# A change to a kernel

A Trainium2 kernel in raw Bass. Each change is traced through the code before it is run; then its result is given, and at the end why.

## The inputs

From the reference program:

~~~python
kernel_name = 'mk_flamingo_gated_d2_seqx_r8_9b3e4b'
~~~

The reference program's inputs, by name, type and shape:

~~~text
x: float32 [16, 128, 256]
ctx_2048: float32 [16, 128, 256]
mask_BxS2_if1: int32 [16, 128]
g_xattn: float32 [2]
g_ffn: float32 [2]
L0_xattn_ln_w: float32 [256]
L0_xattn_ln_b: float32 [256]
L0_xattn_wq: float32 [2048, 256]
L0_xattn_wq_scale: float32 []
L0_xattn_q_in_scale: float32 [256]
L0_xattn_wqx: float32 [2048, 256]
L0_xattn_wqx_scale: float32 []
L0_xattn_qx_in_scale: float32 [256]
L0_xattn_wk: float32 [1024, 256]
L0_xattn_wk_scale: float32 []
L0_xattn_k_in_scale: float32 [256]
L0_xattn_wv: float32 [1024, 256]
L0_xattn_wv_scale: float32 []
L0_xattn_v_in_scale: float32 [256]
L0_xattn_w_kv_x: float32 [2048, 256]
L0_xattn_qln_w: float32 [128]
L0_xattn_qln_b: float32 [128]
L0_xattn_kln_w: float32 [128]
L0_xattn_kln_b: float32 [128]
L0_xattn_qxln_w: float32 [128]
L0_xattn_qxln_b: float32 [128]
L0_xattn_kxln_w: float32 [128]
L0_xattn_kxln_b: float32 [128]
L0_xattn_wproj: float32 [256, 4096]
L0_xattn_proj_w_scale: float32 []
L0_xattn_proj_in_scale: float32 []
L0_xattn_proj_smooth: float32 [4096]
L0_ffn_gate_w: float32 [704, 256]
L0_ffn_up_w: float32 [704, 256]
L0_ffn_down_w: float32 [256, 704]
L0_ffn_gate_s: float32 [704]
L0_ffn_up_s: float32 [704]
L0_ffn_down_s: float32 [256]
L1_xattn_w_q: float32 [256, 256]
L1_xattn_w_k: float32 [64, 256]
L1_xattn_w_v: float32 [64, 256]
L1_xattn_w_o: float32 [256, 256]
L1_xattn_b_o: float32 [256]
L1_ffn_w_gate: float32 [256, 8]
L1_ffn_w1: float32 [8, 256, 1024]
L1_ffn_w2: float32 [8, 1024, 256]
~~~

## The kernel

This version passes the check below. Parts that the changes do not touch are left out, as marked.

~~~python
from contextlib import ExitStack
import numpy as np
import concourse.bass as bass
from concourse import mybir
F32 = mybir.dt.float32
FR = mybir.dt.float32r
BF16 = mybir.dt.bfloat16
I32 = mybir.dt.int32
U32 = mybir.dt.uint32
U16 = mybir.dt.uint16
ALU = mybir.AluOpType
ACT = mybir.ActivationFunctionType
AX = mybir.AxisListType.X
NB = 16
S = 128
H = 256
NT = NB * S
EPS = 1e-5
G = 8
N = G * NB
# ... lines 21 to 27 left out
CAP = 256
# ... lines 29 to 32 left out
SC1 = float(1 / np.sqrt(8.0))
# ... lines 34 to 44 left out
        self.sem, self.n = sem, 0
# ... lines 46 to 50 left out
def build(nc, x, xctxT, maskT, maskrow, small, wqT, wqxT, wkT, wvT, wkvT, smooth, wprojT, gateT, upT, downT, downs,
          w1q, w1k, w1v, w1o, bo, wgate, w1, w2, out):
    AT, NSMALL = small_columns()
    ctx = ExitStack()
    with ctx:
        def sem(name):
            return ctx.enter_context(nc.semaphore("s_" + name))
# ... lines 58 to 60 left out
            def sb(name, shape, dt=F32):
                return stack.enter_context(nc.sbuf_tensor(name, shape, dt))
# ... lines 63 to 68 left out
        SS = psum("SS", [128, 512])
        PO = psum("PO", [128, 2, 512])
        PC = psum("PC", [128, 512])
# ... lines 72 to 74 left out
        sb = sbt(ctx)
        X = sb("X", [128, NB, H])
        sm = sb("sm", [128, NSMALL])
        identf = sb("identf", [128, 128])
        identb = sb("identb", [128, 128], BF16)
        negib = sb("negib", [128, 128], BF16)
        with nc.sbuf_tensor("XQ", [128, 2, 2, NT], FR) as XQ:
            pass
        ZX = sb("ZX", [128, 2, 2, NT])
        XF = ZX[:, 0]
        st = sb("st", [128, NB, 6])
        mv = sb("mv", [128, NB, 2])
# ... lines 87 to 92 stand in the diff
            q4, j = divmod(b, 4)
            o = 512 * q4 + 256 * (j % 2)
            return ZX[:, 1, j // 2, o:o + 256]
        xr = rows(X)
        s_act, s_dve, s_pool = sem("act"), sem("dve"), sem("pool")
        acs, vs, ps = Steps(s_act), Steps(s_dve), Steps(s_pool)
        def newton(e, own, v, y, w, last=None):
            for r in range(3):
                e.tensor_tensor(w, y, y, ALU.mult).then_inc(*own.up())
                e.wait_ge(*own.at())
                if own is vs:
                    e.scalar_tensor_tensor(out=w, in0=w, scalar=-0.5, in1=v, op0=ALU.mult, op1=ALU.mult).then_inc(*own.up())
                    e.wait_ge(*own.at())
                    e.scalar_tensor_tensor(out=y, in0=w, scalar=1.5, in1=y, op0=ALU.add, op1=ALU.mult).then_inc(*own.up())
# ... lines 107 to 110 left out
                e.tensor_scalar(w, w, -0.5, 1.5, ALU.mult, ALU.add).then_inc(*own.up())
                e.wait_ge(*own.at())
                if r == 2 and last is not None:
# ... lines 114 to 117 left out
        def guess(v, val, y, signal=None):
            v.tensor_scalar(y.bitcast(U32), val.bitcast(U32), 1, None, ALU.logical_shift_right).then_inc(*vs.up())
            v.wait_ge(*vs.at())
            i = v.tensor_scalar(y.bitcast(I32), y.bitcast(I32), -1.0, float(MAGIC), ALU.mult, ALU.add)
            if signal is not None:
# ... lines 123 to 126 left out
        def moments(v, src, bs):
            for b in bs:
                v.bn_stats(st[:, b, :], src(b)).then_inc(*vs.up())
            v.wait_ge(*vs.at())
            for b in bs:
                v.bn_aggr(mv[:, b, :], st[:, b, :]).then_inc(*vs.up())
            v.wait_ge(*vs.at())
        def root_guess(v, bs, signal=None):
            r = slice(bs[0], bs[-1] + 1)
            v.tensor_scalar(rt[:, 0, r], mv[:, r, 1], EPS, None, ALU.add).then_inc(*vs.up())
            v.wait_ge(*vs.at())
            guess(v, rt[:, 0, r], rt[:, 1, r], signal)
        def root_rounds(e, own, bs, last=None):
            r = slice(bs[0], bs[-1] + 1)
            newton(e, own, rt[:, 0, r], rt[:, 1, r], rt[:, 2, r], last)
        def scaled(v, src, dst, bs, signal=None):
            for b in bs:
                i = v.tensor_scalar(dst(b), src(b), mv[:, b, 0:1], rt[:, 1, b:b + 1], ALU.subtract, ALU.mult)
            if signal is not None:
                i.then_inc(signal, 1)
            else:
                i.then_inc(*vs.up())
        s_x = [sem(f"x{i}") for i in range(4)]
        s_small, s_ident, s_identb, s_th, s_cx = (sem(n) for n in ("small", "ident", "identb", "th", "cx"))
        s_lguess, s_lroot = sem("lguess"), sem("lroot")
        s_lnorm = sem("lnorm")
        att0 = ExitStack()
        sb = sbt(att0)
        XB = sb("XB", [128, 2, 2, NT], BF16)
        CH = sb("CH", [128, 2, NT], FR)
        CL = sb("CL", [128, 2, NT], FR)
# ... lines 158 to 162 left out
        WH0 = sb("WH0", [128, 2, 768], FR)
        WL0 = sb("WL0", [128, 2, 768], FR)
        early = ExitStack()
        sb = sbt(early)
# ... lines 167 to 169 left out
        sb = sbt(att0)
        PH1 = sb("PH1", [128, 4, H], FR)
        PLo1 = sb("PLo1", [128, 4, H], FR)
# ... lines 173 to 179 left out
        WH = [WH0, sb("WH1", [128, 2, 768], FR)]
        WL = [WL0, sb("WL1", [128, 2, 768], FR)]
        W3 = [sb(f"W3{i}", [128, 2, 3, 256], BF16) for i in range(2)]
        PH = [sb("PH0", [128, 4, H], FR), PH1]
        PLo = [sb("PLo0", [128, 4, H], FR), PLo1]
# ... lines 185 to 193 left out
        Y = sb("Y", [128, 512], BF16)
        M = sb("M", [128, 512], BF16)
        RB = [sb(f"RB{i}", [128, 512], BF16) for i in range(2)]
        RT = sb("RT", [128, 512], FR)
# ... lines 198 to 204 stand in the diff
        quads = [range(4 * q4, 4 * q4 + 4) for q4 in range(4)]
        s_zm, s_zroot, s_zv = (sem(n) for n in ("zm", "zroot", "zv"))
        s_qturn, s_lnt, s_qm, s_qs, s_q = (sem(n) for n in ("qturn", "lnt", "qm", "qs", "q"))
        s_c, s_ch, s_ctx = (sem(n) for n in ("c", "ch", "ctx"))
# ... lines 209 to 214 left out
        s_S, s_mx, s_ST, s_ex, s_LO, s_y0, s_ys, s_rb, s_T2, s_rt, s_C, s_add = (
            sem(n) for n in ("S", "mx", "ST", "ex", "LO", "y0", "ys", "rb", "T2", "rt", "C", "add"))
# ... lines 217 to 250 left out
        def sp_proj_weights(sp, g):
            sp.wait_ge(s_w3, 2 * g + 2)
            sp.wait_ge(s_wl, 2 * g + 2)
            for part in range(2):
                r0 = 2048 * part + 256 * g
                sp.dma_start(WR[:, 512 * part:512 * part + 512].rearrange("p (c n) -> p c n", c=2),
                             wprojT[r0:r0 + 256, :].rearrange("(c p) n -> p c n", p=128)).then_inc(s_w, 16)
        def sp_smooth(sp, g):
# ... lines 259 to 262 left out
            for part in range(2):
                r0 = 2048 * part + 256 * g
                sp.dma_start(RSM[g % 2][:, :, 1 - part, :],
                             rsm_d[0:1, r0:r0 + 256].rearrange("a (j d) -> a j d", j=2).broadcast_to([128, 2, 128])).then_inc(
# ... lines 267 to 272 left out
        def sp_attention_0(sp):
            xv = x.rearrange("b p h -> p b h")
            for i in range(4):
                sp.dma_start(X[:, 4 * i:4 * i + 4, :], xv[:, 4 * i:4 * i + 4, :]).then_inc(s_x[i], 16)
# ... lines 277 to 307 left out
        def pe_proj(pe, i):
            g, b = divmod(i, NB)
            wh, wl, wb = WH[g % 2], WL[g % 2], W3[g % 2]
            bs = slice(S * b, S * b + S)
# ... lines 312 to 355 left out
        def pe_scores(pe, i):
            q, k = high(QT[i % 2][:]), high(KT[i % 2][:])
            if i:
                pe.wait_ge(s_ex, i)
# ... lines 360 to 375 left out
        def pe_weigh(pe, i):
            p, v = PP[i % 2], (V[i % 7], VR1[i % 4])
            pe.wait_ge(s_vq, i + 1)
            if i == N - 1:
                pe.wait_ge(s_ex, N)
            if i:
                pe.wait_ge(s_y0, i)
# ... lines 383 to 386 left out
        def pe_turn(pe, i):
            pe.wait_ge(s_rb, i + 1)
            if i:
                pe.wait_ge(s_add, i)
# ... lines 391 to 403 left out
        def pe_turn_z(pe, q4):
            pe.wait_ge(s_lnorm, q4 + 1)
# ... lines 406 to 436 left out
        def act_quad_turned(a, q4):
            for c, bank in ((0, B1), (1, B2)):
# ... lines 439 to 441 left out
                a.activation(LNT[:, c], bank[:], ACT.Identity, bias=col("ln_b", c), scale=col("ln_w", c)).then_inc(s_lnt, 1)
        def act_quad_scale(a, q4, n):
# ... lines 444 to 453 left out
            a.activation(QM[i % 2][:], LNT[:, c], ACT.Abs, scale=scq[:, k, c:c + 1]).then_inc(s_qm, 1)
        def act_context(a, i):
            q4, c = divmod(i, 2)
            a.wait_ge(s_c, 16 * (i + 1))
            a.activation(CH[:, c, 512 * q4:512 * q4 + 512], CR[:], ACT.Copy).then_inc(s_ch, 1)
# ... lines 459 to 464 left out
        def act_weights_upper(a, g, c):
# ... lines 466 to 468 left out
            a.activation(WH[g % 2][:, c], raws(g)[c][:, 0:768], ACT.Copy).then_inc(s_wh, 1)
        def act_weights_proj(a, g):
# ... lines 471 to 475 left out
            a.activation(PH[g % 2][:].rearrange("p c n -> p (c n)"), WR[:], ACT.Copy).then_inc(s_ph, 1)
# ... lines 477 to 492 left out
        def act_expo(a, i):
            a.wait_ge(s_ST, i + 1)
            a.activation(PP[i % 2], SS[:], ACT.Exp, scale=SC0).then_inc(s_ex, 1)
        def act_turned(a, i):
            a.wait_ge(s_T2, i + 1)
            a.activation(RT[:], PT, ACT.Copy).then_inc(s_rt, 1)
        def act_copy_square(a, i):
# ... lines 500 to 508 left out
            a.activation(V[i % 7][:, :, 0:128], PA[:, 512:1024].rearrange("p (z d) -> p z d", d=128)[:, ::3, :],
                         ACT.Copy).then_inc(s_vev, 1)
        def act_turn_z(a, q4):
            for c, bank in ((0, B1), (1, B2)):
                a.wait_ge(s_tz, 2 * q4 + c + 1)
                a.activation(XF[:, c, 512 * q4:512 * q4 + 512], bank[:], ACT.Copy).then_inc(s_xf, 1)
# ... lines 515 to 560 left out
        def dve_quad_round(v, q4, n):
# ... lines 562 to 566 left out
            v.scalar_tensor_tensor(out=s_[:], in0=m[:], scalar=QMIN, in1=y[:], op0=ALU.max, op1=ALU.add).then_inc(*vs.up())
# ... lines 568 to 816 left out
        sb = sbt(ctx)
# ... lines 818 to 827 left out
        sb = sbt(kv_stack)
        K6 = sb("K6", [128, G, NT], BF16)
        VS = sb("VS", [128, NB, G, 9])
        ones1 = sb("ones1", [128, 128], BF16)
        MS = sb("MS", [128, NB, 128], BF16)
        mcf = sb("mcf", [128, NB])
        BO = sb("BO", [128, H])
        qsc = nc.dram_tensor("qsc", [3, H, NT], BF16, kind="Internal").ap()
        ksc = nc.dram_tensor("ksc", [3, 64, NT], BF16, kind="Internal").ap()
        QPART = (0, 0, 1, 0, 2, 1)
        KPART = (0, 1, 0, 2, 0, 1)
        NP = len(QPART)
        ffn0 = ExitStack()
        sb = sbt(ffn0)
# ... lines 842 to 873 left out
        s_qst = [sem(f"qst{i}") for i in range(4)]
        def layer_root_count(layer, q4):
            return 3 * (layer - 1) + q4 + 1
        def layer_norm_count(layer, q4):
            return 4 * (layer - 1) + q4 + 1
        def after_attention_0(e):
            e.wait_ge(s_add, N)
            e.wait_ge(s_xf, 6)
        def sp_feed_forward_0(sp):
# ... lines 883 to 888 left out
            sp.dma_start(DS[:], downs.broadcast_to([128, H])).then_inc(s_fd, 16)
# ... lines 890 to 894 left out
            sp.dma_start(mrow, maskrow.broadcast_to([128, NT])).then_inc(s_row, 16)
            sp.dma_start(mcol[:], maskT).then_inc(s_row, 16)
            sp.dma_start(BO[:], bo.broadcast_to([128, H])).then_inc(s_row, 16)
# ... lines 898 to 907 left out
            for half in range(2):
                sp.dma_start(K6[64 * half + 48:64 * half + 49, :, :].rearrange("o g (b t) -> o (g b) t", t=128),
                             ones1[:]).then_inc(s_kg, 16)
                for z in range(NP):
                    r0 = 64 * half + 8 * z
                    sp.dma_start(K6[r0:r0 + 8, :, :], ksc[KPART[z]].rearrange("(g d) t -> d g t", d=8)).then_inc(s_kg, 16)
# ... lines 914 to 962 left out
        def pe_last_turn(pe):
            pe.wait_ge(s_lnorm, layer_norm_count(1, 3))
# ... lines 965 to 968 left out
        def pe_query_turn(pe, q4):
            pe.wait_ge(s_lnorm, layer_norm_count(2, q4))
# ... lines 971 to 1012 left out
        def act_parts(a, q4):
            q = slice(512 * q4, 512 * q4 + 512)
            a.wait_ge(s_xf, 2 * q4 + 2)
            a.activation(XH[:, :, q], XF[:, :, q], ACT.Copy).then_inc(s_xh, 1)
        def act_silu(a, q4, n):
# ... lines 1018 to 1022 left out
            a.activation(SG[i % 2][0:m, :], bank[i % 2][0][0:m, :], ACT.Silu,
                         scale=sm[0:m, AT["gate_s"] + n:AT["gate_s"] + n + 1]).then_inc(s_silu, 1)
        def act_keys_values(a, q4):
# ... lines 1026 to 1029 left out
            a.activation(ks[:, 0, :], PAh[0][0:64, :], ACT.Copy).then_inc(s_ka, 1)
            a.wait_ge(s_kr, q4 + 1)
            a.activation(ks[:, 1, :], RK, ACT.Copy).then_inc(s_ka, 1)
            a.wait_ge(s_kv, q4 + 1)
            a.activation(VS[:, 4 * q4:4 * q4 + 4, :, 0:8], PAh[1][:, 0:256].rearrange("p (b g d) -> p b g d", g=G, d=8),
                         ACT.Copy).then_inc(s_kvr, 1)
        def act_last_turn(a):
            for c, ps_ in ((0, B1), (1, B2)):
                a.wait_ge(s_tz, 6 + c + 1)
                a.activation(XF[:, c, 1536:2048], ps_[:], ACT.Copy).then_inc(s_xf, 1)
            act_parts(a, 3)
        def act_query_turn(a, q4):
            for c, ps_ in enumerate((B1[:], B2[:]) if q4 == 3 else PAh):
# ... lines 1043 to 1046 left out
                a.activation(XF[:, c, 512 * q4:512 * q4 + 512], ps_, ACT.Copy).then_inc(s_qxt, 1)
        def act_query_proj(a, q4):
# ... lines 1049 to 1052 left out
            if q4 >= 2:
                a.wait_ge(s_qst[q4 - 2], 32)
            for ti, ps_ in enumerate((SS[:], POa) if q4 == 3 else PAh):
                a.wait_ge(s_qp, 2 * q4 + ti + 1)
                a.activation(qs[:, ti, 0, :], ps_, ACT.Copy).then_inc(s_qpa, 1)
                a.wait_ge(s_qr, 2 * q4 + ti + 1)
                a.activation(qs[:, ti, 1, :], RQ[ti], ACT.Copy).then_inc(s_qpa, 1)
        def act_feed_forward_0(a):
            after_attention_0(a)
            a.wait_ge(s_f, 32)
            for n in range(2):
                a.activation(GH[:, n], GR[:, n], ACT.Copy).then_inc(s_gh, 1)
# ... lines 1065 to 1080 left out
        def dve_parts(v, q4):
            q = slice(512 * q4, 512 * q4 + 512)
            v.wait_ge(s_xh, q4 + 1)
            v.tensor_tensor(XL[:, :, q], XF[:, :, q], XH[:, :, q], ALU.subtract).then_inc(s_xld, 1)
# ... lines 1085 to 1094 left out
        def dve_keys_values(v, q4):
# ... lines 1096 to 1099 left out
            v.tensor_tensor(RK, PAh[0][0:64, :], ks[:, 0, :], ALU.subtract).then_inc(s_kr, 1)
            v.wait_ge(s_ka, 2 * q4 + 2)
            v.tensor_tensor(ks[:, 2, :], RK, ks[:, 1, :], ALU.subtract).then_inc(s_kl, 1)
        def dve_masks(v):
# ... lines 1104 to 1109 left out
            v.tensor_tensor(MS[:], mrf.rearrange("p (b m) -> p b m", m=128),
                            caus[:].unsqueeze(1).broadcast_to([128, NB, 128]), ALU.add).then_inc(*vs.up())
            v.tensor_copy(mcf[:], mcol[:]).then_inc(*vs.up())
# ... lines 1113 to 1115 left out
        def dve_layer_root(v, layer, q4, own):
            bs = range(4 * q4, 4 * q4 + 4)
            moments(v, xr, bs)
            if own:
                root_guess(v, bs)
                root_rounds(v, vs, bs)
            else:
                root_guess(v, bs, s_lguess)
        def dve_layer_scale(v, layer, q4, own):
            if not own:
                v.wait_ge(s_lroot, layer_root_count(layer, q4))
            scaled(v, xr, z_of, range(4 * q4, 4 * q4 + 4), s_lnorm)
        def dve_down(v, q4):
            for j in range(4):
                b = 4 * q4 + j
                v.wait_ge(s_down, b + 1)
                v.tensor_tensor(X[:, b, :], (B1, B2)[b % 2][:, 0:H], X[:, b, :], ALU.add).then_inc(s_fx, 1)
            v.wait_ge(s_fx, 4 * q4 + 4)
        def dve_query_proj(v, q4):
            qs = QS2[q4 % 2]
            for ti, ps_ in enumerate((SS[:], POa) if q4 == 3 else PAh):
                v.wait_ge(s_qpa, 4 * q4 + 2 * ti + 1)
                v.tensor_tensor(RQ[ti], ps_, qs[:, ti, 0, :], ALU.subtract).then_inc(s_qr, 1)
                v.wait_ge(s_qpa, 4 * q4 + 2 * ti + 2)
                v.tensor_tensor(qs[:, ti, 2, :], RQ[ti], qs[:, ti, 1, :], ALU.subtract).then_inc(s_ql, 1)
        def dve_feed_forward_0(v):
            after_attention_0(v)
            v.wait_ge(s_gh, 1)
            v.tensor_tensor(GL[:, 0], GR[:, 0], GH[:, 0], ALU.subtract).then_inc(s_gl0, 1)
# ... lines 1145 to 1149 left out
            v.tensor_tensor(DW[:, 0:5, :], DW[:, 0:5, :], DS[:].unsqueeze(1).broadcast_to([128, 5, H]), ALU.mult)
# ... lines 1151 to 1174 left out
        def pool_query_stores(p, q4):
            for ti in range(2):
                p.wait_ge(s_ql, 2 * q4 + ti + 1)
                p.dma_start(qsc[:, 128 * ti:128 * ti + 128, 512 * q4:512 * q4 + 512].rearrange("a f t -> f a t"),
                            QS2[q4 % 2][:, ti]).then_inc(s_qst[q4], 16)
        def pool_parts(p, q4):
            q = slice(512 * q4, 512 * q4 + 512)
            p.wait_ge(s_xh, q4 + 1)
            p.tensor_tensor(XL[:, :, q], XF[:, :, q], XH[:, :, q], ALU.subtract).then_inc(s_xlp, 1)
        def pool_layer_root(p, layer, q4):
            p.wait_ge(s_lguess, layer_root_count(layer, q4))
            root_rounds(p, ps, range(4 * q4, 4 * q4 + 4), s_lroot)
        def pool_feed_forward_0(p):
            after_attention_0(p)
            p.wait_ge(s_gh, 2)
            p.tensor_tensor(GL[:, 1], GR[:, 1], GH[:, 1], ALU.subtract).then_inc(s_gl1, 1)
            pool_parts(p, 1)
            p.memset(VS[:, :, :, 8:9], 1.0).then_inc(s_vone, 1)
# ... lines 1193 to 1198 left out
            pool_layer_root(p, 2, 0)
            pool_layer_root(p, 2, 1)
            pool_query_stores(p, 0)
            pool_layer_root(p, 2, 2)
# ... lines 1203 to 1206 left out
        sb = sbt(att1)
        Q6 = sb("Q6", [128, 16, NT], BF16)
        WO = sb("WO", [128, 2, H])
        WG = sb("WG", [128, 2, E])
# ... lines 1211 to 1221 stand in the diff
        trif = ti[:].bitcast(F32)
        OT = [B1, B2]
        TR = [SS, PC]
        STB = PO[:].rearrange("p a n -> p (a n)")
# ... lines 1226 to 1239 stand in the diff
        def heads_at(i):
            b, d = divmod(i, 4)
            return b, 2 * d, slice(128 * b, 128 * b + 128)
        def after_feed_forward_0(e):
            e.wait_ge(s_ql, 8)
        def sp_next_rows(sp, k):
            sp.wait_ge(s_lnorm, 8 + k + 1)
            for b in next_bs[k]:
                sp.dma_start(zrow[128 * b:128 * b + 128, :], z_of(b)).then_inc(s_zr, 16)
        def sp_maxima(sp, b):
            sp.wait_ge(s_mte, b + 1)
# ... lines 1251 to 1273 stand in the diff
                                 trif.unsqueeze(1).broadcast_to([128, NT * H // 128 // 128, 128])).then_inc(s_z, 16)
                if n - 2 in NEXT:
                    sp_next_rows(sp, NEXT[n - 2])
        def pe_raw(pe, i):
            b, g0, tok_ = heads_at(i)
            if i == 0:
                pe.wait_ge(s_mask, 1)
                pe.wait_ge(s_kg, 16 * 2 * (NP + 1))
            else:
                pe.wait_ge(s_mx, N + i)
            if i % 16 == 0:
                pe.wait_ge(s_qg[b // 4], 16 * 2 * NP)
            for half in range(2):
                pe.matmul(PAh[half], identb[:], MS[:, b, :].unsqueeze(1).broadcast_to([128, 4, 128]), start=True, stop=False)
            for n in range(8):
                half, g2, pp = n // 4, n // 2 % 2, n % 2
                r = slice(64 * half, 64 * half + 8)
                t = pe.matmul(PA[:, 128 * n:128 * n + 128], Q6[r, 2 * (g0 + g2) + pp, tok_], K6[r, g0 + g2, tok_],
                              start=False, stop=n % 4 == 3)
            t.then_inc(s_S, 1)
        def pe_max_turn(pe, b):
# ... lines 1295 to 1302 stand in the diff
        def pe_shifted_1(pe, i):
            b, g0, tok_ = heads_at(i)
            if i % 4 == 0:
                pe.wait_ge(s_mr[b % 2], 32 * (b // 2 + 1))
            if i:
                pe.wait_ge(s_ex, N + i)
            for half in range(2):
                r = slice(64 * half, 64 * half + 8 * NP + 1)
                for g2 in range(2):
                    g = g0 + g2
                    o = 512 * half + 256 * g2
                    t = pe.matmul(STB[:, o:o + 256], K6[r, g, tok_], Q6[r, 2 * g:2 * g + 2, tok_], start=True, stop=True)
            t.then_inc(s_ST, 1)
# ... lines 1316 to 1356 stand in the diff
        def pe_out_proj(pe, b):
            pe.wait_ge(s_oe, b + 1)
            if b == 0:
                pe.wait_ge(s_wog, 32)
            if b >= 5:
                pe.wait_ge(s_lg, b - 4)
            for c in range(2):
                t = pe.matmul(PC[:, 0:H], AOT[:, c, :], WO[:, c, :], start=c == 0, stop=c == 1)
# ... lines 1365 to 1367 left out
        def pe_next_turn(pe, b):
            if b >= 12:
                pe.wait_ge(s_lnorm, 8 + 3 + (b == 15) + 1)
                pe.wait_ge(s_mx, N + N1)
                pe.wait_ge(s_ex, N + N1)
# ... lines 1373 to 1380 stand in the diff
        def pe_logits(pe, b):
            pe.wait_ge(s_xt, b + 1)
            if b <= 10:
                pe.wait_ge(s_y0, N + 2 * b + 12)
            for c in range(2):
                t = pe.matmul(next_bank(b)[:, 256:256 + E], XF[:, c, 128 * b:128 * b + 128], WG[:, c, :], start=c == 0, stop=c == 1)
# ... lines 1387 to 1417 stand in the diff
                pe_logits(pe, b)
        def act_max_turned(a, b):
            a.wait_ge(s_mt, b + 1)
            if b >= 2:
                a.wait_ge(s_mr[b % 2], 32 * (b // 2))
            a.activation(MT[b % 2][:], SS[0:32, 256:384], ACT.Copy).then_inc(s_mte, 1)
        def act_expo_1(a, i):
            b = i // 4
            if i == 0:
# ... lines 1427 to 1441 stand in the diff
                a.wait_ge(s_T2, N + u - 1)
            a.activation(OTS[u % 2][:], OT[u % 2][:], ACT.Copy).then_inc(s_rt, 1)
        def act_out_turn(a, b):
            a.wait_ge(s_ot1, b + 1)
            if b:
                a.wait_ge(s_C, N + b)
            a.activation(AOT[:].rearrange("p c n -> p (c n)"), SS[:, 0:256], ACT.Copy).then_inc(s_oe, 1)
        def act_next_turn(a, b):
            a.wait_ge(s_nt, b + 1)
            a.activation(XF[:, :, 128 * b:128 * b + 128], next_bank(b)[:, 0:256].rearrange("p (c n) -> p c n", c=2),
# ... lines 1452 to 1474 stand in the diff
            b, d = divmod(i, 4)
            v.wait_ge(s_S, N + i + 1)
            if d == 0 and b >= 2:
                v.wait_ge(s_mt, b - 1)
            v.tensor_reduce(mxb[b % 2][:].rearrange("p (h a) -> p h a", h=2)[:, :, 4 * d:4 * d + 4],
# ... lines 1480 to 1490 stand in the diff
            if hb == 0 and b >= 2:
                v.wait_ge(s_ot1, b - 1)
            o = AO[b % 2][:, 128 * hb:128 * hb + 128].rearrange("p (g j d) -> p j g d", j=4, d=8)
            v.tensor_tensor(o, t4[:, :, :, 0:8], rl[:].unsqueeze(3).broadcast_to([128, 4, 4, 8]), ALU.mult).then_inc(s_y0, 1)
        def dve_residual_1(v, b):
            v.wait_ge(s_C, N + b + 1)
            v.wait_ge(s_xb, b + 1)
            v.scalar_tensor_tensor(out=X[:, b, :], in0=PC[:, 0:H], scalar=th[:, 1:2], in1=X[:, b, :], op0=ALU.mult,
                                   op1=ALU.add).then_inc(s_add, 1)
        def dve_logits(v, b):
# ... lines 1501 to 1517 stand in the diff
            v.tensor_copy(tri[:], trif).then_inc(s_rcd, 1)
            for n_, dst in enumerate((order[:], bcol[:], pcol[:], spare[:].rearrange("p e z -> p (e z)"))):
                v.wait_ge(s_rcp, n_ + 2)
# ... lines 1521 to 1550 stand in the diff
            if b == 0:
                p.wait_ge(s_kvr, 4)
# ... lines 1553 to 1574 stand in the diff
            p.affine_select(out=trif, in_=trif, compare_op=ALU.is_gt, fill=0.0, base=0, pattern=[[1, 128]],
                            channel_multiplier=-1).then_inc(s_rcp, 1)
            for n_, (n, base, step, cm) in enumerate(((E, E, -1, 0), (NB, 0, 1, 0), (1, 0, 1, 1), (2 * E, NT, 128, 1))):
                p.wait_ge(s_rcd, n_ + 1)
                p.iota(ti[:, 0:n], pattern=[[step, n]], base=base, channel_multiplier=cm).then_inc(s_rcp, 1)
            p.wait_ge(s_rcd, 5)
# ... lines 1581 to 1601 stand in the diff
        sb = sbt(moe)
        slots = sb("slots", [128, CAP], BF16)
        si = sb("si", [128, CAP], I32)
# ... lines 1605 to 1614 left out
        W2 = [sb(f"W2{i}", [128, 8, H]) for i in range(2)]
        D = [sb(f"D{i}", [128, 2, H]) for i in range(2)]
        DH, DL = ([sb(f"DT{n}{i}", [128, 2, CAP], FR) for i in range(2)] for n in "HL")
        W1H, W1L = ([sb(f"W1{n}{i}", [128, 2, FF], FR) for i in range(2)] for n in "HL")
        W2H, W2L = ([sb(f"W2{n}{i}", [128, 8, H], FR) for i in range(2)] for n in "HL")
        HF = [sb(f"HF{i}", [128, 2, CAP]) for i in range(2)]
        HH, HL = (sb(f"HT{n}", [128, 8, CAP], FR) for n in "HL")
        EO = [sb(f"EO{i}", [128, 2, H]) for i in range(2)]
        GA = XF.rearrange("p c t -> p (c t)").rearrange("p (b h) -> p b h", h=H)
# ... lines 1624 to 1634 left out
        def bc(ap):
            return ap.unsqueeze(2).broadcast_to([128, NB, E])
        def be(ap):
            return ap.unsqueeze(1).broadcast_to([128, NB, E])
        def after_attention_1(e):
            e.wait_ge(s_lg, NB)
# ... lines 1641 to 1648 left out
        def sp_experts(sp):
# ... lines 1650 to 1659 left out
            for q4 in range(4):
                sp.wait_ge(s_fx, F16 + E + q4 + 1)
                sp.dma_start(ov[:, 4 * q4:4 * q4 + 4, :], X[:, 4 * q4:4 * q4 + 4, :]).then_inc(s_out, 16)
# ... lines 1663 to 1676 left out
        def pe_tokens_turn(pe, x_):
            i = x_ % 2
            pe.wait_ge(s_d[i], 32 * (x_ // 2 + 1))
            if x_:
                pe.wait_ge(s_lg, F16 + x_)
            for c in range(2):
                for s2 in range(2):
                    t = pe.transpose(POa[:, 256 * c + 128 * s2:256 * c + 128 * s2 + 128], D[i][:, s2, 128 * c:128 * c + 128],
                                     identf[:])
            t.then_inc(s_nt, 1)
        def pe_hidden_1(pe, x_, f2):
            i, n = x_ % 2, 4 * x_ + f2
            ps_ = (SS, B1)[n % 2]
            if f2 == 0:
                pe.wait_ge(s_wl, F16 + 2 * x_ + 2)
                pe.wait_ge(s_lg, F16 + x_ + 1)
            if n >= 2:
                pe.wait_ge(s_silu, F24 + n - 1)
            for z in range(2):
                ff = slice(256 * f2 + 128 * z, 256 * f2 + 128 * z + 128)
# ... lines 1697 to 1724 left out
        def act_split_w(a, x_):
            i = x_ % 2
            a.wait_ge(s_e[i], 32 * (x_ // 2 + 1))
            for z in range(2):
# ... lines 1729 to 1731 left out
                a.activation(W1H[i][:].rearrange("p c n -> p (c n)")[:, s_], W1[i][:].rearrange("p c n -> p (c n)")[:, s_],
                             ACT.Copy).then_inc(s_wh, 1)
            for z in range(2):
# ... lines 1735 to 1737 left out
                a.activation(W2H[i][:].rearrange("p c n -> p (c n)")[:, s_], W2[i][:].rearrange("p c n -> p (c n)")[:, s_],
                             ACT.Copy).then_inc(s_wh, 1)
        def act_tokens(a, x_):
# ... lines 1741 to 1743 left out
            a.activation(DH[x_ % 2][:].rearrange("p c s -> p (c s)"), POa, ACT.Copy).then_inc(s_xt, 1)
        def act_gelu(a, x_, f2):
# ... lines 1746 to 1754 left out
            a.activation(HH[:, 2 * f2:2 * f2 + 2, :].rearrange("p f s -> p (f s)"), hf, ACT.Copy).then_inc(s_hi, 1)
        def act_experts(a):
            after_attention_1(a)
            a.wait_ge(s_sub, 1)
            a.activation(L2[:], LG[:], ACT.Exp).then_inc(s_exp, 1)
# ... lines 1760 to 1767 left out
        def dve_routing(v):
            v.tensor_reduce(MX, LG[:], AX, ALU.max).then_inc(*vs.up())
            v.wait_ge(*vs.at())
            v.tensor_tensor(LG[:], LG[:], bc(MX), ALU.subtract).then_inc(s_sub, 1)
# ... lines 1772 to 1785 left out
            v.tensor_reduce(LOC, OH[:], AX, ALU.add).then_inc(*vs.up())
# ... lines 1787 to 1791 left out
            for z in range(2):
# ... lines 1793 to 1795 left out
                v.scalar_tensor_tensor(out=TI[:, :, z], in0=w[:, 0:E], scalar=128.0, in1=TU[:, :, z], op0=ALU.mult,
                                       op1=ALU.add).then_inc(*vs.up())
# ... lines 1798 to 1801 left out
            v.tensor_tensor(TI[:], TI[:], spare[:], ALU.add).then_inc(*vs.up())
            v.wait_ge(*vs.at())
            v.tensor_tensor(TI[:], TI[:], TU[:], ALU.subtract).then_inc(*vs.up())
# ... lines 1805 to 1807 left out
            v.tensor_reduce(SUM, L2[:], AX, ALU.add).then_inc(*vs.up())
# ... lines 1809 to 1815 left out
        def dve_split_w(v, x_):
# ... lines 1817 to 1819 left out
            for z in range(2):
                h, l, r = (w[i][:].rearrange("p c n -> p (c n)")[:, 1024 * z:1024 * z + 1024] for w in (W1H, W1L, W1))
                v.wait_ge(s_wh, F16 + 4 * x_ + z + 1)
                v.tensor_tensor(l, r, h, ALU.subtract).then_inc(s_wl, 1)
        def dve_tokens(v, x_):
# ... lines 1825 to 1828 left out
            v.tensor_tensor(DL[i][:].rearrange("p c s -> p (c s)"), POa, DH[i][:].rearrange("p c s -> p (c s)"),
                            ALU.subtract).then_inc(s_lg, 1)
        def dve_hidden_lower(v, x_, f2):
# ... lines 1832 to 1836 left out
            v.tensor_tensor(hl, HF[n % 2][:].rearrange("p f s -> p (f s)"), hh, ALU.subtract).then_inc(s_hd, 1)
        def dve_output(v, x_):
# ... lines 1839 to 1843 left out
            v.tensor_copy(EO[i][:, 1, :], PC[:, 0:H]).then_inc(s_fx, 1)
# ... lines 1845 to 1873 left out
        def pool_split_w(p, x_):
# ... lines 1875 to 1877 left out
            for z in range(2):
                h, l, r = (w[i][:].rearrange("p c n -> p (c n)")[:, 1024 * z:1024 * z + 1024] for w in (W2H, W2L, W2))
                p.wait_ge(s_wh, F16 + 4 * x_ + z + 3)
                p.tensor_tensor(l, r, h, ALU.subtract).then_inc(s_w3, 1)
# ... lines 1882 to 1939 left out
def lay_out(a):
# ... lines 1941 to 1949 left out
    p0, p1 = "L0_xattn_", "L1_xattn_"
# ... lines 1951 to 1983 left out
~~~

## The check

Each version is built for the chip and then run in the instruction-level simulator with its race detector on. The run must end, and the outputs must be finite and agree with the reference within bounds. A version can fail by a data race, a semaphore race, a deadlock, NaN or inf, wrong values, a read of memory that it has not written, or a refusal by the build. The simulator fills memory that was never written with NaN and refuses most reads of bytes that still belong to an earlier tile.

## Change 1, to the kernel above

~~~diff
--- before.py
+++ after.py
@@ -87,6 +87,7 @@
         rt = sb("rt", [128, 3, NB])
         th = sb("th", [128, 4])
         cx = sb("cx", [128, 1])
+        half = sb("half", [128, 12])
         def col(name, i=0):
             return sm[:, AT[name] + i:AT[name] + i + 1]
         def z_of(b):
@@ -198,7 +199,6 @@
         mx = [sb(f"mx{i}", [128, 4], BF16) for i in range(2)]
         vv = [sb(f"vv{i}", [128, 12]) for i in range(2)]
         yy = [sb(f"yy{i}", [128, 12]) for i in range(2)]
-        half = sb("half", [128, 12])
         kinds = ("s_q", "s_qx", "s_k", "s_v")
         scales = ("wqs", "wqxs", "wks", "wvs")
         xc = xctxT.rearrange("(c p) t -> p c t", p=128)
@@ -1211,11 +1211,12 @@
         AO = [sb(f"AO{i}", [128, H]) for i in range(2)]
         AOT = sb("AOT", [128, 2, 128])
         rl = sb("rl", [128, 4, 4])
-        VPH, VPL = ([sb(f"VP{n}{i}", [128, 8, 128], FR) for i in range(2)] for n in "HL")
+        VP = [sb(f"VP{i}", [128, 8, 128], FR) for i in range(2)]
+        sel = sb("sel", [128, 4, 9])
         OTS = [sb(f"OTS{i}", [128, 512]) for i in range(2)]
         PH1 = [sb(f"PE1{i}", [128, 2, 512], FR) for i in range(2)]
         PL1 = [sb(f"PL1{i}", [128, 2, 512], FR) for i in range(2)]
-        P1 = [sb(f"P1{i}", [128, 1024]) for i in range(2)]
+        P1 = [sb(f"P1{i}", [128, 1024]) for i in range(3)]
         mxb = [sb(f"mxb{i}", [128, 32], BF16) for i in range(2)]
         MT = [sb(f"MT{i}", [32, 128], BF16) for i in range(2)]
         ti = sb("ti", [128, 128], I32)
@@ -1226,14 +1227,14 @@
         N1 = NB * 4
         s_wog = sem("wog")
         s_qg = [sem(f"qg{i}") for i in range(4)]
-        s_sel, s_ot1, s_oe = (sem(n) for n in ("sel", "ot1", "oe"))
+        s_sel, s_selm, s_ot1, s_oe = (sem(n) for n in ("sel", "selm", "ot1", "oe"))
         s_vpz, s_vp, s_up1, s_lo1, s_lo2, s_xb = (sem(n) for n in ("vpz", "vp", "up1", "lo1", "lo2", "xb"))
         s_mt, s_mte = sem("mt"), sem("mte")
         s_mr = [sem("mr0"), sem("mr1")]
         s_nt, s_xt, s_lgp, s_lg, s_zr = (sem(n) for n in ("nt", "xt", "lgp", "lg", "zr"))
         s_rcp, s_rcd, s_z = sem("rcp"), sem("rcd"), sem("z")
         next_bs = [range(0, 4), range(4, 8), range(8, 12), range(12, 15), range(15, 16)]
-        NEXT = {28: 0, 44: 1, 60: 2, 72: 3, 76: 4}
+        NEXT = {31: 0, 47: 1, 63: 2, 75: 3, 79: 4}
         def every(n, k, first, limit):
             i = (n - first) // k
             return i if n >= first and (n - first) % k == 0 and i < limit else None
@@ -1251,23 +1252,28 @@
             for half in range(2):
                 sp.dma_start(Q6[64 * half + 48:64 * half + 49, :, 128 * b:128 * b + 128],
                              MT[b % 2][16 * half:16 * half + 16, :]).then_inc(s_mr[b % 2], 16)
+        def sp_queries(sp, q4, half):
+            if half == 0:
+                sp.wait_ge(s_qst[q4], 32)
+            for z in range(NP):
+                r0 = 64 * half + 8 * z
+                src = qsc[QPART[z]].rearrange("(a h d) t -> h d a t", h=2, d=8)[half]
+                sp.dma_start(Q6[r0:r0 + 8, :, 512 * q4:512 * q4 + 512], src[:, :, 512 * q4:512 * q4 + 512]).then_inc(
+                    s_qg[q4], 16)
         def sp_attention_1(sp):
             sp.wait_ge(s_down, 16)
             sp.dma_start(WO[:], w1o.rearrange("(c p) n -> p c n", p=128)).then_inc(s_wog, 16)
             sp.dma_start(WG[:], wgate.rearrange("(c p) n -> p c n", p=128)).then_inc(s_wog, 16)
             sp.wait_ge(s_mask, 1)
-            for q4 in range(4):
-                sp.wait_ge(s_qst[q4], 32)
+            for q4 in range(2):
                 for half in range(2):
-                    for z in range(NP):
-                        r0 = 64 * half + 8 * z
-                        src = qsc[QPART[z]].rearrange("(a h d) t -> h d a t", h=2, d=8)[half]
-                        sp.dma_start(Q6[r0:r0 + 8, :, 512 * q4:512 * q4 + 512], src[:, :, 512 * q4:512 * q4 + 512]).then_inc(
-                            s_qg[q4], 16)
-            for n in range(N1 + 17):
+                    sp_queries(sp, q4, half)
+            for n in range(N1 + 18):
                 b = every(n, 4, 5, NB)
                 if b is not None:
                     sp_maxima(sp, b)
+                    if b < 4:
+                        sp_queries(sp, 2 + b // 2, b % 2)
                 if n == 40:
                     sp.wait_ge(s_rcp, 6)
                     sp.dma_start(eout[0:NT, :].rearrange("(p r) h -> p (r h)", p=128).rearrange("p (n f) -> p n f", f=128),
@@ -1295,8 +1301,6 @@
             pe.wait_ge(s_mx, N + 4 * b + 4)
             if b:
                 pe.wait_ge(s_mte, b)
-            if b >= 2:
-                pe.wait_ge(s_y0, N + 2 * b - 3)
             if b >= 3:
                 pe.wait_ge(s_oe, b - 2)
             pe.matmul(SS[0:32, 256:384], mxb[b % 2][:], negib[:], start=True, stop=True).then_inc(s_mt, 1)
@@ -1316,41 +1320,42 @@
         def pe_weigh_1(pe, i):
             b, g0, tok_ = heads_at(i)
             u = i // 2
-            vh, vl = (w[b % 2][:].rearrange("p g n -> p (g n)") for w in (VPH, VPL))
+            vp = VP[b % 2][:].rearrange("p g n -> p (g n)")
             if i % 4 == 0:
                 pe.wait_ge(s_vp, 2 * b + 2)
             if u >= 2 and i % 2 == 0:
                 pe.wait_ge(s_rt, N + u - 1)
+            pe.wait_ge(s_lo1, i + 1)
             for g2 in range(2):
                 g = g0 + g2
                 o = 128 * g - 32 * (g % 4)
                 n = slice(256 * g2, 256 * g2 + 256)
-                pe.wait_ge(s_lo2 if g2 else s_lo1, i + 1)
-                pe.matmul(OT[u % 2][:], vh[:, o:o + 128], PH1[i % 2][:, :, n], start=g % 4 == 0, stop=False)
-                pe.matmul(OT[u % 2][:], vl[:, o:o + 128], PH1[i % 2][:, :, n], start=False, stop=False)
-                t = pe.matmul(OT[u % 2][:], vh[:, o:o + 128], PL1[i % 2][:, :, n], start=False, stop=g % 4 == 3)
+                if g2:
+                    pe.wait_ge(s_lo2, i + 1)
+                pe.matmul(OT[u % 2][:], vp[:, o:o + 128], PH1[i % 2][:, :, n], start=g % 4 == 0, stop=False)
+                t = pe.matmul(OT[u % 2][:], vp[:, o:o + 128], PL1[i % 2][:, :, n], start=False, stop=g % 4 == 3)
             t.then_inc(s_LO, 1)
         def pe_turn_1(pe, u):
             b = u // 2
+            if u == 0:
+                pe.wait_ge(s_selm, 1)
             pe.wait_ge(s_rt, N + u + 1)
             if u % 2 == 0:
-                pe.wait_ge(s_mte, min(b + 2, NB))
+                pe.wait_ge(s_mte, min(b + 3, NB))
                 if b:
                     pe.wait_ge(s_oe, b)
             if u % 2 and b:
                 pe.wait_ge(s_add, N + b)
             if u % 2 and b >= 5:
                 pe.wait_ge(s_xt, b - 4)
-            if u % 2 and b >= 6:
-                pe.wait_ge(s_lg, b - 5)
             for j in range(4):
                 pp, half = divmod(j, 2)
                 o = 256 * half + 128 * pp
-                t = pe.transpose(TR[u % 2][:, 128 * j:128 * j + 128], OTS[u % 2][:, o:o + 128], identf[:])
+                t = pe.matmul(TR[u % 2][:, 36 * j:36 * j + 36], OTS[u % 2][:, o:o + 128], sel[:].rearrange("p g c -> p (g c)"),
+                              start=True, stop=True)
             t.then_inc(s_T2, 1)
         def pe_out_turn(pe, b):
             pe.wait_ge(s_y0, N + 2 * b + 2)
-            pe.wait_ge(s_mte, min(b + 3, NB))
             for c in range(2):
                 t = pe.transpose(SS[:, 128 * c:128 * c + 128], AO[b % 2][:, 128 * c:128 * c + 128], identf[:])
             t.then_inc(s_ot1, 1)
@@ -1373,8 +1378,6 @@
             else:
                 pe.wait_ge(s_lnorm, 8 + b // 4 + 1)
                 pe.wait_ge(s_add, N + b + 5)
-                if b:
-                    pe.wait_ge(s_lg, b)
             for c in range(2):
                 t = pe.transpose(next_bank(b)[:, 128 * c:128 * c + 128], z_of(b)[:, 128 * c:128 * c + 128], identf[:])
             t.then_inc(s_nt, 1)
@@ -1387,31 +1390,31 @@
             t.then_inc(s_lgp, 1)
         def pe_attention_1(pe):
             after_feed_forward_0(pe)
-            for n in range(N1 + 17):
-                b = every(n, 4, 33, NB - 4)
-                if b is not None:
-                    pe_next_turn(pe, b)
-                b = every(n, 4, 15, NB)
-                if b is not None:
-                    pe_out_turn(pe, b)
-                u = every(n, 2, 12, 2 * NB)
-                if u is not None:
-                    pe_turn_1(pe, u)
+            for n in range(N1 + 18):
+                if 0 <= n - 8 < N1:
+                    pe_shifted_1(pe, n - 8)
                 b = every(n, 4, 5, NB)
                 if b is not None:
                     pe_max_turn(pe, b)
-                if 0 <= n - 7 < N1:
-                    pe_shifted_1(pe, n - 7)
-                b = every(n, 4, 35, NB - 4)
+                if n < N1:
+                    pe_raw(pe, n)
+                if 0 <= n - 10 < N1:
+                    pe_weigh_1(pe, n - 10)
+                b = every(n, 4, 36, NB - 4)
                 if b is not None:
                     pe_logits(pe, b)
-                if 0 <= n - 9 < N1:
-                    pe_weigh_1(pe, n - 9)
                 b = every(n, 4, 16, NB)
                 if b is not None:
+                    pe_out_turn(pe, b)
+                b = every(n, 4, 17, NB)
+                if b is not None:
                     pe_out_proj(pe, b)
-                if n < N1:
-                    pe_raw(pe, n)
+                b = every(n, 4, 34, NB - 4)
+                if b is not None:
+                    pe_next_turn(pe, b)
+                u = every(n, 2, 13, 2 * NB)
+                if u is not None:
+                    pe_turn_1(pe, u)
             for b in range(NB - 4, NB):
                 pe_next_turn(pe, b)
             for b in range(NB - 4, NB):
@@ -1427,15 +1430,15 @@
                 a.wait_ge(s_qst[2], 32)
                 a.wait_ge(s_qst[3], 32)
             a.wait_ge(s_ST, N + i + 1)
-            if i >= 2:
-                a.wait_ge(s_lo1, i - 1)
-                a.wait_ge(s_lo2, i - 1)
-            a.activation(P1[i % 2][:], STB, ACT.Exp, bias=mcf[:, b:b + 1], scale=SC1).then_inc(s_ex, 1)
+            if i >= 3:
+                a.wait_ge(s_lo1, i - 2)
+                a.wait_ge(s_lo2, i - 2)
+            a.activation(P1[i % 3][:], STB, ACT.Exp, bias=mcf[:, b:b + 1], scale=SC1).then_inc(s_ex, 1)
         def act_upper(a, i):
             a.wait_ge(s_sel, i + 1)
             if i >= 2:
                 a.wait_ge(s_LO, N + i - 1)
-            a.activation(PH1[i % 2][:].rearrange("p a n -> p (a n)"), P1[i % 2][:], ACT.Copy).then_inc(s_up1, 1)
+            a.activation(PH1[i % 2][:].rearrange("p a n -> p (a n)"), P1[i % 3][:], ACT.Copy).then_inc(s_up1, 1)
         def act_evac_out(a, u):
             a.wait_ge(s_LO, N + 2 * u + 2)
             if u >= 2:
@@ -1452,23 +1455,23 @@
                          ACT.Copy).then_inc(s_xt, 1)
         def act_attention_1(a):
             after_feed_forward_0(a)
-            for n in range(N1 + 17):
+            for n in range(N1 + 18):
+                b = every(n, 4, 17, NB)
+                if b is not None:
+                    act_out_turn(a, b)
+                b = every(n, 4, 35, NB - 4)
+                if b is not None:
+                    act_next_turn(a, b)
+                if 0 <= n - 8 < N1:
+                    act_expo_1(a, n - 8)
                 b = every(n, 4, 5, NB)
                 if b is not None:
                     act_max_turned(a, b)
-                u = every(n, 2, 11, 2 * NB)
+                if 0 <= n - 9 < N1:
+                    act_upper(a, n - 9)
+                u = every(n, 2, 12, 2 * NB)
                 if u is not None:
                     act_evac_out(a, u)
-                b = every(n, 4, 15, NB)
-                if b is not None:
-                    act_out_turn(a, b)
-                if 0 <= n - 8 < N1:
-                    act_upper(a, n - 8)
-                if 0 <= n - 7 < N1:
-                    act_expo_1(a, n - 7)
-                b = every(n, 4, 33, NB - 4)
-                if b is not None:
-                    act_next_turn(a, b)
             for b in range(NB - 4, NB):
                 act_next_turn(a, b)
         def dve_maximum_1(v, i):
@@ -1480,11 +1483,11 @@
                             PA[:].rearrange("p (h a m) -> p h a m", h=2, m=128), AX, ALU.max).then_inc(s_mx, 1)
         def dve_lower(v, i):
             v.wait_ge(s_up1, i + 1)
-            v.tensor_tensor(PL1[i % 2][:, :, 0:256], P1[i % 2][:].rearrange("p (h n) -> p h n", h=2)[:, :, 0:256],
-                            PH1[i % 2][:, :, 0:256], ALU.subtract).then_inc(s_lo1, 1)
+            v.tensor_tensor(PL1[i % 2][:, :, 0:320], P1[i % 3][:].rearrange("p (h n) -> p h n", h=2)[:, :, 0:320],
+                            PH1[i % 2][:, :, 0:320], ALU.subtract).then_inc(s_lo1, 1)
         def dve_normalise(v, u):
             b, hb = divmod(u, 2)
-            t4 = TR[u % 2][:].rearrange("p (j g c) -> p j g c", g=4, c=32)
+            t4 = TR[u % 2][:, 0:144].rearrange("p (j g c) -> p j g c", g=4, c=9)
             v.wait_ge(s_T2, N + u + 1)
             v.reciprocal(rl[:], t4[:, :, :, 8]).then_inc(*vs.up())
             v.wait_ge(*vs.at())
@@ -1501,17 +1504,17 @@
             v.wait_ge(s_lgp, b + 1)
             v.tensor_copy(LG[:, b, :], next_bank(b)[:, 256:256 + E]).then_inc(s_lg, 1)
         def dve_next_root(v, k):
-            v.wait_ge(s_add, N + next_bs[k][-1] + 1)
-            moments(v, xr, next_bs[k])
-            if k > 2:
-                root_guess(v, next_bs[k])
-                root_rounds(v, vs, next_bs[k])
-            else:
-                root_guess(v, next_bs[k], s_lguess)
+            bs = next_bs[k]
+            r = slice(bs[0], bs[-1] + 1)
+            v.wait_ge(s_add, N + bs[-1] + 1)
+            moments(v, xr, bs)
+            v.tensor_scalar(rt[:, 0, r], mv[:, r, 1], EPS, None, ALU.add).then_inc(s_lguess, 1)
         def dve_next_scale(v, k):
-            if k <= 2:
-                v.wait_ge(s_lroot, layer_root_count(3, k))
-            scaled(v, xr, z_of, next_bs[k], s_lnorm)
+            v.wait_ge(s_lroot, layer_root_count(3, k))
+            for b in next_bs[k]:
+                t = v.scalar_tensor_tensor(out=z_of(b), in0=X[:, b, :], scalar=mv[:, b, 0:1],
+                                           in1=rt[:, 1, b:b + 1].broadcast_to([128, H]), op0=ALU.subtract, op1=ALU.mult)
+            t.then_inc(s_lnorm, 1)
         def dve_routing_constants(v):
             v.memset(onesb[:], 1.0)
             v.wait_ge(s_rcp, 1)
@@ -1521,30 +1524,34 @@
                 v.tensor_copy(dst, ti[:, 0:dst.shape[1]]).then_inc(s_rcd, 1)
         def dve_attention_1(v):
             after_feed_forward_0(v)
-            for vp in VPH + VPL:
+            for vp in VP:
                 t = v.tensor_scalar(vp[:].rearrange("p g n -> p (g n)"), identf[:, 0:1].broadcast_to([128, 1024]), 0.0, None,
                                     ALU.mult)
             t.then_inc(s_vpz, 1)
-            for n in range(N1 + 17):
+            i4 = identf[:].rearrange("p (g c) -> p g c", c=32)
+            v.tensor_tensor(sel[:], i4[:, :, 0:9], i4[:, :, 9:18], ALU.add).then_inc(s_selm, 1)
+            for n in range(N1 + 18):
                 if n == 40:
                     dve_routing_constants(v)
-                b = every(n, 4, 36, NB - 4)
+                u = every(n, 2, 14, 2 * NB)
+                if u is not None:
+                    dve_normalise(v, u)
+                b = every(n, 4, 37, NB - 4)
                 if b is not None:
                     dve_logits(v, b)
-                u = every(n, 2, 12, 2 * NB)
-                if u is not None:
-                    dve_normalise(v, u)
-                if 0 <= n - 8 < N1:
-                    dve_lower(v, n - 8)
-                b = every(n, 4, 16, NB)
+                b = every(n, 4, 18, NB)
                 if b is not None:
                     dve_residual_1(v, b)
+                if n < N1:
+                    dve_maximum_1(v, n)
+                if 0 <= n - 9 < N1:
+                    dve_lower(v, n - 9)
                 if n in NEXT:
                     dve_next_root(v, NEXT[n])
-                if n - 2 in NEXT:
+                    if NEXT[n] > 2:
+                        dve_next_scale(v, NEXT[n])
+                if n - 2 in NEXT and NEXT[n - 2] <= 2:
                     dve_next_scale(v, NEXT[n - 2])
-                if n < N1:
-                    dve_maximum_1(v, n)
             for b in range(NB - 4, NB):
                 dve_logits(v, b)
         def pool_values(p, b):
@@ -1553,22 +1560,26 @@
                 p.wait_ge(s_vpz, 1)
             if b >= 2:
                 p.wait_ge(s_LO, N + 4 * b - 4)
-            p.tensor_copy(VPH[b % 2][:, :, 0:9], VS[:, b]).then_inc(s_vp, 1)
+            p.tensor_copy(VP[b % 2][:, :, 0:9], VS[:, b]).then_inc(s_vp, 1)
             p.wait_ge(s_vp, 2 * b + 1)
-            p.tensor_tensor(VPL[b % 2][:, :, 0:9], VS[:, b], VPH[b % 2][:, :, 0:9], ALU.subtract).then_inc(s_vp, 1)
+            p.tensor_tensor(VP[b % 2][:, :, 9:18], VS[:, b], VP[b % 2][:, :, 0:9], ALU.subtract).then_inc(s_vp, 1)
         def pool_bias(p, b):
             if b == 0:
                 p.wait_ge(s_mask, 1)
             p.tensor_tensor(X[:, b, :], X[:, b, :], BO[:], ALU.add).then_inc(s_xb, 1)
         def pool_select(p, i):
             p.wait_ge(s_ex, N + i + 1)
-            p1 = P1[i % 2][:].rearrange("p (h n) -> p h n", n=128)
+            p1 = P1[i % 3][:].rearrange("p (h n) -> p h n", n=128)
             p.affine_select(out=p1, in_=p1, compare_op=ALU.is_ge, fill=0.0, base=0, pattern=[[0, 8], [1, 128]],
                             channel_multiplier=-1).then_inc(s_sel, 1)
         def pool_lower(p, i):
             p.wait_ge(s_up1, i + 1)
-            p.tensor_tensor(PL1[i % 2][:, :, 256:512], P1[i % 2][:].rearrange("p (h n) -> p h n", h=2)[:, :, 256:512],
-                            PH1[i % 2][:, :, 256:512], ALU.subtract).then_inc(s_lo2, 1)
+            p.tensor_tensor(PL1[i % 2][:, :, 320:512], P1[i % 3][:].rearrange("p (h n) -> p h n", h=2)[:, :, 320:512],
+                            PH1[i % 2][:, :, 320:512], ALU.subtract).then_inc(s_lo2, 1)
+        def pool_next_root(p, k):
+            r = slice(next_bs[k][0], next_bs[k][-1] + 1)
+            p.wait_ge(s_lguess, layer_root_count(3, k))
+            p.tensor_tensor(rt[:, 1, r], rt[:, 0, r], half[:, 0:len(next_bs[k])], ALU.pow).then_inc(s_lroot, 1)
         def pool_routing_constants(p):
             p.memset(trif, 1.0).then_inc(*ps.up())
             p.wait_ge(*ps.at())
@@ -1581,21 +1592,21 @@
             p.memset(trif, 0.0).then_inc(s_rcp, 1)
         def pool_attention_1(p):
             after_feed_forward_0(p)
-            for n in range(N1 + 17):
+            for n in range(N1 + 18):
                 if n == 40:
                     pool_routing_constants(p)
-                b = every(n, 4, 4, NB)
+                if 0 <= n - 8 < N1:
+                    pool_select(p, n - 8)
+                if 0 <= n - 9 < N1:
+                    pool_lower(p, n - 9)
+                b = every(n, 4, 6, NB) if n else 0
                 if b is not None:
                     pool_values(p, b)
-                b = every(n, 4, 6, NB)
+                b = every(n, 4, 7, NB)
                 if b is not None:
                     pool_bias(p, b)
-                if 0 <= n - 8 < N1:
-                    pool_lower(p, n - 8)
-                if 0 <= n - 7 < N1:
-                    pool_select(p, n - 7)
-                if n in NEXT and NEXT[n] <= 2:
-                    pool_layer_root(p, 3, NEXT[n])
+                if n in NEXT:
+                    pool_next_root(p, NEXT[n])
         att1.close()
         kv_stack.close()
         moe = ExitStack()
~~~

### Trace

1. Hunks in order.
- `half` moves from `att0` to `ctx`.
- `VPH/VPL` become `VP` (two tiles); `sel` is new; `P1` goes from two slots to three.
- `s_selm` is new; `NEXT` is shifted.
- `sp_queries` splits the Q6 loads.
- `pe_max_turn`, `pe_turn_1`, `pe_out_turn` and `pe_next_turn` lose waits on `s_y0`, `s_mte` and `s_lg`.
- `pe_weigh_1` uses two products; `pe_turn_1` multiplies by `sel` into 36-column pieces of SS/PC.
- The PE, ACT, DVE and Pool schedules are reordered over `N1 + 18` trips.
- `act_expo_1`, `act_upper`, the lowers and `pool_select` index `P1[i % 3]`; the lower split moves to 320.
- Layer-3 roots move to Pool `pow`; the scale becomes `scalar_tensor_tensor`.
- `pool_values` writes `VP` columns 0:9 and 9:18, and its call becomes `every(n, 4, 6, NB) if n else 0`.

2. `half`: `ctx` outlives `att0`, so `pool_next_root` reads a live tile. The lines that fill it are left out, so the sign of the exponent is not visible. Loop variables named `half` are local to their functions in the printed code.

3. Arithmetic of `VP` and `sel`. Window `o = 128*g - 32*(g%4)` puts group g at rows 32(g%4) to 32(g%4)+17, and 18 < 32. `sel[k,g,c]` is 1 at k = 32g+c and k = 32g+9+c, so the product adds upper and lower parts. Output 4×36 = 144 columns matches `TR[u % 2][:, 0:144]` with c=9. Each piece is a single start/stop matmul in disjoint columns, so clearing the written-bits harms nothing. The first read of `sel` is behind `pe.wait_ge(s_selm, 1)`.

4. `P1` with three slots. Expo(3) rewrites slot 0 after `s_lo1 >= 1` and `s_lo2 >= 1`, which are lower(0); lower(0) waited for upper(0). A middle trip, i=30, waits 28, which is lower(27). i=63 waits 61, lower(60). The slots hold. For `PL1`, g2=0 reads columns 0:256, DVE's alone; g2=1 reads 256:512 after `s_lo2` too. That closes on the two waits, `s_lo1` and `s_lo2`.

5. Are the removed PSUM waits still covered?
- Bank SS: max_turn(b) at n=4b+5 follows `s_mx` 4b+4, from maximum(4b+3) at DVE n=4b+3. Normalise u=2b-6 (n=4b+2) stands before it in the strict FIFO DVE queue. Moreover `s_oe >= b-2` needs out_turn(b-3), which waited `s_y0` N+2b-4, covering u up to 2b-5. Closed directly by `s_oe`.
- out_turn(b) at 4b+16 follows turn 2b, which waited `s_mte` b+3; max_turn(b+3) comes only at 4b+17.
- Bank PC: next_turn(b) waits `s_add` N+b+5, hence out_proj(b+4), which already waited `s_lg` b. The odd turn of block b waits `s_add` N+b, so out_proj(b-1) and its `s_lg` b-5.

6. Roots: `s_lguess` and `s_lroot` now rise for k=0..4 to 7..11, which matches `layer_root_count(3, k)`. Root k=0 at n=31 follows residual(3) at n=30; k=4 at 79 follows residual(15) at 78. Scale 2 at n=65 precedes next_turn(8) at PE n=66. SP stores for k=4 at n=81, inside 82 trips.

7. `sp_queries`: b=0..3 give (2,0), (2,1), (3,0), (3,1). `s_qg[2]` reaches 12×16 = 192, as `pe_raw` demands. Moved tiles: mxb and MT slide into space lower in `att1`; whether that meets QS2, still read by stores, depends on left-out declarations and stays open.

8. Cycles: PE n=4b+5 waits only ACT's out_turn at the head of the same trip, which waits PE n-1. weigh(n-10) needs the lowers of n-1; DVE's lower(n-9) needs ACT n, which needs Pool n-1. No cycle appears.

9. Pool's call of `pool_values`. By hand: n=0 gives b=0 by the `else 0`. n=1..5: n < first, None. n=6: `(6 - 6) // 4` = 0 with remainder 0 and 0 < 16, so b=0 once more. n=10 gives b=1, n=66 gives b=15. `pool_values(p, 0)` therefore runs twice, seventeen calls in all.

10. Does the extra call break a count? At n=0 the copy raises `s_vp` to 1, the wait for 1 holds, and the subtract raises it to 2. At n=6 the copy writes `VP[0][:, :, 0:9]` again, but `p.wait_ge(s_vp, 2 * b + 1)` is a wait for 1 and `s_vp` is already 2. The following `p.tensor_tensor(VP[b % 2][:, :, 9:18], VS[:, b], VP[b % 2][:, :, 0:9], ...)` reads columns that the preceding copy may still be writing. `s_vp` ends at 4.
 b=1 (n=10): wait for 3, value 4 before the copy finishes. b=15: wait for 31, value already 32. Every later call has lost its wait between copy and subtract.

11. Is that order supplied elsewhere? The two Pool instructions are adjacent, with only that wait between. The Trainium skill, in its GPSIMD engine reference, says that completion does not hold back the next Pool instruction. Its stale case is partitions of another core; here each core reads its own partitions, so silicon may come out right, but no completion wait separates write from read.

12. The consumer too: weigh(4) waits `s_vp >= 4`, met by the repeated values(0), before values(1) at n=10. It is held back only indirectly: `s_lo1` needs upper(4), then select(4), queued at Pool n=12 behind values(1). That rests on Pool queue order, not on a wait for the write. No hang follows, since the count only runs ahead; the repeated writes carry equal values.

13. Weighing: the certain fault is the double call, which makes every later `s_vp` wait two increments early. The first unordered pair is the second copy into `VP[0]` and the subtract that reads it. Left-out placement around QS2 is a lesser, possible race of the same kind. If same-queue Pool order counts as enough, values stay right. The forecast is a data race.

Verdict before the run: it fails with a data race (chance of passing: 23 in 100).

### Result

The version failed with a data race.

~~~text
RaceCondition: Single-core race (core 0)
WRITE(VP0) without proper synchronization with prior op READ(VP0) which is Pool instruction #614, but this WRITE is only synchronized with Pool instructions through #613.
Prior Instruction I-22279 :  PL TensorTensor wait:S[s_vp]>=1 out=[dt.float32r@VP0_set+9:[[1024, 128], [128, 8], [1, 9]]] in=[dt.float32@VS_set:[[1152, 128], [1, 72]], dt.float32r@VP0_set:[[1024, 128], [128, 8], [1, 9]]] op=AluOpType.subtract  update:S[s_vp]++1
Current Instruction I-22282 :  PL TensorCopy wait:S[s_vpz]>=1 out=[dt.float32r@VP0_set:[[1024, 128], [128, 8], [1, 9]]] in=[dt.float32@VS_set:[[1152, 128], [1, 72]]]  update:S[s_vp]++1
~~~

## Why change 1 failed

Another version passed the same check. Against the failing version:

~~~diff
--- before.py
+++ after.py
@@ -1599,7 +1599,7 @@
                     pool_select(p, n - 8)
                 if 0 <= n - 9 < N1:
                     pool_lower(p, n - 9)
-                b = every(n, 4, 6, NB) if n else 0
+                b = every(n, 4, 6, NB)
                 if b is not None:
                     pool_values(p, b)
                 b = every(n, 4, 7, NB)
~~~

The fault is a write-after-read on `VP[0]` inside Pool's queue. `b = every(n, 4, 6, NB) if n else 0` gives b=0 at n=0, and `every` gives b=0 again at n=6, so `pool_values(p, 0)` runs twice.

- In the first call the copy raises `s_vp` to 1. The subtract I-22279 then waits for 1 and reads `VP0` columns 0:9.
- The second call's copy, I-22282, rewrites those columns. At b=0 it is guarded by `s_kvr` and `s_vpz`, not by the subtract's `s_vp` value of 2. Pool is therefore synchronized only through #613, while the reader is #614.

The message supplies the deciding rule for compute instructions such as these two: a write must be synchronized with an earlier read of the same bytes, even on Pool's own queue.

The repair makes sixteen calls, with b=0 once. For b>=2 the copy waits `s_LO` N + 4b - 4. That covers weigh(4b-5), whose block had waited for `s_vp` 2(b-2)+2. This cures the fault and restores every later `s_vp` count.

On a chip the reported pair looks harmless: the copy writes the same bytes, and the GPSIMD page has each core start the next instruction after its own share. The later subtracts, whose wait is already met, use the same cores and partitions; no page settles whether their writes have landed (not run).

The trace in hindsight. Step 9 decided it: b=0 at n=0 and n=6, seventeen calls. Step 13 names the wrong pair: "The first unordered pair is the second copy into `VP[0]` and the subtract that reads it". The reported pair comes earlier: the first call's subtract reading `VP0`, then the second call's copy. Step 10 traced both instructions but checked only the read after the copy. Its counts hold: `s_vp` 2 before the second call and 4 after, wait 3 for b=1, wait 31 for b=15. The lost copy-to-subtract wait of steps 10 and 11 and the early `s_vp` of step 12 come from the same double call, so the passing version lacks both. Steps 2 and 7 rested on left-out lines; the passing run settles them for the simulator only. Step 8's "waits only" is false: in trip n=4b+5 turn 2b-4 also waits `s_mte` b+1 from that trip's `act_max_turned(a, b)`, and `pe_out_proj` of block b-3 can wait `s_lg` from that trip's `dve_logits`. Both rest on PE work issued earlier, so its conclusion of no cycle stands.

To carry over. When a schedule condition is edited, list every trip at which it fires and count the calls per index. For a repeated call, check both its write against the previous call's reads and every semaphore count that assumes one call per index.
